# A change to a kernel

A Trainium2 kernel in raw Bass. Each change is traced through the code before it is run; then its result is given, and at the end why.

## The inputs

The reference program's inputs, by name, type and shape:

~~~text
L0_attn_x: float32 [16, 256, 256]
L0_attn_w_q: float32 [256, 256]
L0_attn_b_q: float32 [256]
L0_attn_w_k: float32 [256, 256]
L0_attn_b_k: float32 [256]
L0_attn_w_v: float32 [256, 256]
L0_attn_b_v: float32 [256]
L0_attn_w_g: float32 [256, 256]
L0_attn_b_g: float32 [256]
L0_attn_w_o: float32 [256, 256]
L0_attn_b_o: float32 [256]
L0_attn_gn_weight: float32 [256]
L0_attn_gn_bias: float32 [256]
L0_ffn_router_w: float32 [8, 256]
L0_ffn_gate_up_proj: float32 [8, 256, 1024]
L0_ffn_down_proj: float32 [8, 512, 256]
L0_ffn_shared_gate_w: float32 [256, 512]
L0_ffn_shared_up_w: float32 [256, 512]
L0_ffn_shared_down_w: float32 [512, 256]
~~~

## The kernel

This version passes the check below. Parts that the changes do not touch are left out, as marked.

~~~python
from contextlib import ExitStack
import numpy as np
import concourse.bass as bass
from concourse import mybir
F32 = mybir.dt.float32
F32R = mybir.dt.float32r
I32 = mybir.dt.int32
ALU = mybir.AluOpType
ACT = mybir.ActivationFunctionType
X = mybir.AxisListType.X
P = 128
SEQS, SEQ, D = 16, 256, 256
HEADS = 8
HD = D // HEADS
HALF = HD // 2
PAIRS = SEQS // 2
TOK = 2 * SEQ
TILES = TOK // P
NTILE = SEQS * SEQ // P
KT = D // P
EXPERTS, FF = 8, 512
FT = FF // P
# ... lines 23 to 26 left out
SEAT = 3
# ... lines 28 to 31 left out
def build(nc, x, w_q, b_q, w_k, b_k, w_v, b_v, w_g, b_g, w_o, b_o, gn_w, gn_b, router_w,
          gate_up, down, sh_gate, sh_up, sh_down, rotation, squares, token_seats, free_seats, out):
    ctx = ExitStack()
    with ctx:
        def scratch(name, shape, dt=F32):
            return nc.dram_tensor(name, shape, dt, kind="Internal").ap()
        def f32(ap):
# ... lines 39 to 45 stand in the diff
        sb = tensors(ctx)
        ident = sb("ident", [P, P])
        causal = sb("causal", [P, P])
        before = sb("before", [P, P])
# ... lines 50 to 52 left out
        minus_half = sb("minus_half", [P, TILES * HEADS])
# ... lines 54 to 76 left out
        seat = sb("seat", [P, RING, SEAT], I32)
        dest = sb("dest", [P, RING], I32)
        places = ExitStack()
        with places:
            p_sb = tensors(places)
            retT = p_sb("retT", [P, 2, TOK])
            y = p_sb("y", [P, TILES, D])
            yT = p_sb("yT", [P, 2, KT, TOK], F32R)
            x_res = p_sb("x_res", [P, TILES, D])
            x1T = p_sb("x1T", [P, 2, KT, TOK], F32R)
# ... lines 87 to 100 stand in the diff
        sb = tensors(ctx)
        w_dn = sb("w_dn", [P, EXPERTS, FT, D])
        w_gu = sb("w_gu", [P, EXPERTS, KT, 2 * FF])
# ... lines 104 to 160 left out
        duo = [ctx.enter_context(nc.psum_tensor(f"duo{i}", [P, 2, 512], F32)) for i in range(4)]
        sim_duo = (duo[1], duo[3], duo[0])
        def new(name):
            return ctx.enter_context(nc.semaphore(name))
        class sig:
            apart = new("apart")
            ident_in = new("ident_in")
            first_in = new("first_in")
# ... lines 169 to 179 left out
            xT_ps = new("xT_ps")
            xT_hi = new("xT_hi")
            xT_lo = new("xT_lo")
# ... lines 183 to 192 stand in the diff
            s_ps = new("s_ps")
            s_off = new("s_off")
            s_diag = new("s_diag")
# ... lines 196 to 211 left out
            z_ok = new("z_ok")
# ... lines 213 to 274 left out
        def at(value):
            return max(value, 0) if isinstance(value, int) else value
        def apart(eng):
            eng.sem_inc(sig.apart, 1)
        def has(i):
            return not isinstance(i, int) or 0 <= i < PAIRS
# ... lines 281 to 308 left out
        def one(t):
            return slice(t, t + 1) if isinstance(t, int) else bass.ds(t, 1)
        def spread(vector, n=D):
            return bass.AP(vector.tensor, 0, [[0, P], [1, n]])
        def over(ap, n):
            return bass.AP(ap.tensor, ap.offset, [list(ap.ap[0]), [0, n], *[list(a) for a in ap.ap[1:]]])
# ... lines 315 to 318 left out
        def _(sp):
            sp.dma_start(ident[:, :], squares[:, 0:P]).then_inc(sig.ident_in, 16)
# ... lines 321 to 327 stand in the diff
            sp.dma_start(raw_gu[:, 0, :, :], sh_gate.rearrange("(k p) n -> p k n", p=P)).then_inc(sig.raw_in, 16)
            sp.dma_start(raw_gu[:, 1, :, :], sh_up.rearrange("(k p) n -> p k n", p=P)).then_inc(sig.raw_in, 16)
            sp.dma_start(raw_d[:, :, :], sh_down.rearrange("(k p) n -> p k n", p=P)).then_inc(sig.raw_in, 16)
            sp.dma_start(raw_r[:, :], router_w).then_inc(sig.raw_in, 16)
            sp.dma_start(causal[:, :], squares[:, P:2 * P]).then_inc(sig.c_in, 16)
            sp.dma_start(before[:, :], squares[:, 2 * P:3 * P]).then_inc(sig.c_in, 16)
            sp.dma_start(ones[:, :], squares[:, 3 * P:4 * P]).then_inc(sig.c_in, 16)
            sp.dma_start(priority[:, :], squares[:, 4 * P:4 * P + EXPERTS]).then_inc(sig.c_in, 16)
            sp.dma_start(slot_no[:, :], squares[:, 4 * P + EXPERTS:4 * P + EXPERTS + SLOTS]).then_inc(sig.c_in, 16)
            o = 4 * P + EXPERTS + SLOTS
            sp.dma_start(region[:, :], squares[:, o:o + EXPERTS]).then_inc(sig.c_in, 16)
            sp.dma_start(start[:, TILES, :], squares[:, o:o + EXPERTS]).then_inc(sig.c_in, 16)
            sp.dma_start(seats[:, :, :], token_seats.rearrange("p (t c) -> p t c", c=SEAT)).then_inc(sig.c_in, 16)
# ... lines 341 to 343 left out
            sp.dma_start(seat_d, free_seats).then_inc(sig.free_out, 16)
# ... lines 345 to 348 left out
            def step(t):
# ... lines 350 to 361 left out
                if isinstance(t, int) and t == PAIRS:
# ... lines 363 to 368 left out
                if isinstance(t, int) and t == PAIRS + 1:
                    sp.wait_ge(sig.x1_out, 32 * PAIRS)
                    sp.wait_ge(sig.zs_ok, 2 * (PAIRS - 1))
                    down_in(7, 8)
                    sp.wait_ge(sig.gu_ps, 2 * FT * PAIRS)
# ... lines 374 to 397 stand in the diff
                sp.wait_ge(sig.zs_ok, at(2 * (p + 1)))
                sp.dma_start(tile_rows(xz_d[0:TOKENS, D:2 * D], p, TILES), zs[:, :, :]).then_inc(sig.zs_out, 16)
            pipeline(sp, step)
            def seat_load(s, r, u):
                if is_slot(s):
                    sp.wait_ge(sig.xz_in[r], at(16 * u))
                    apart(sp)
                    sp.wait_ge(sig.eh_ok, at(s - RING + 1))
                    apart(sp)
                    sp.wait_ge(sig.dest_ok, at(s - RING + 1))
                    apart(sp)
# ... lines 409 to 413 left out
            sp.wait_ge(sig.scat, 16 * NTILE)
# ... lines 415 to 424 left out
        def _(act):
# ... lines 426 to 443 left out
            nc.scalar.activation(wvg[:, 0, :, :], raw_vg[:, :, :], ACT.Copy)\
                .then_inc(sig.w_hi, 1)
            def step(t):
                if has(t - 1):
                    p = t - 1
                    for j in range(8):
                        act.wait_ge(sig.s_ps, at(8 * p + j + 1))
                        act.wait_ge(sig.av_ps, at(4 * p + j // 2 - 1))
                        nc.scalar.activation(sims[:, j % 4, :, 1, :], sim_duo[j % 3][:, :, P:2 * P], ACT.Copy)\
                            .then_inc(sig.s_off, 1)
                    for g in range(2):
                        act.wait_ge(sig.av_ps, at(4 * p + 3 + g))
                        act.wait_ge(sig.var_ok, at(2 * p))
                        nc.scalar.activation(retT[:, g, :], duo[2][:, g, :], ACT.Copy)\
# ... lines 458 to 472 stand in the diff
                    for k in range(KT):
                        act.wait_ge(sig.x1T_ps, at(p + 1))
                        act.wait_ge(sig.gu_ps, at(2 * FT * p))
                        act.wait_ge(sig.lgT_ps, at(p))
                        nc.scalar.activation(x1T[:, 0, k, :], duo[2][:, k, :], ACT.Copy)\
                            .then_inc(sig.x1T_hi, 1)
# ... lines 479 to 486 stand in the diff
                    act.wait_ge(sig.lg_ps, at(p))
                    nc.scalar.activation(lgT[:, :], duo[2][0:EXPERTS, 0, :], ACT.Copy).then_inc(sig.lgT_ok, 1)
# ... lines 489 to 528 left out
            def expert_hi(e):
                act.wait_ge(sig.egu_in[e], 16)
                nc.scalar.activation(w_gu_hi[:, e, :, :], w_gu[:, e, :, :], ACT.Copy).then_inc(sig.ew_hi, 1)
            def later_weights_hi():
                act.wait_ge(sig.raw_in, 16 * 5)
                nc.scalar.activation(wo[:, 0, :, :], raw_o[:, :, :], ACT.Copy).then_inc(sig.w_hi, 1)
                nc.scalar.activation(wsgu[:, :, 0, :, :], raw_gu[:, :, :, :], ACT.Copy).then_inc(sig.w_hi, 1)
                nc.scalar.activation(wsd[:, 0, :, :], raw_d[:, :, :], ACT.Copy).then_inc(sig.w_hi, 1)
# ... lines 537 to 547 stand in the diff
                nc.scalar.activation(hT[:, 0, j, :], h[:, j % 2, :], ACT.Copy)\
                    .then_inc(sig.h_hi, 1)
            pipeline(act, step)
# ... lines 551 to 554 left out
            for k in range(KT):
                act.wait_ge(sig.egu_in[EXPERTS - 1], 16)
                nc.scalar.activation(w_gu_hi[:, EXPERTS - 1, k, :], w_gu[:, EXPERTS - 1, k, :], ACT.Copy)\
                    .then_inc(sig.ew_hi, 1)
            def rows_hi(s):
                if is_slot(s):
                    act.wait_ge(sig.xsT_ps, at(s + 1))
                    act.wait_ge(sig.eg_ps, at(2 * s))
                    nc.scalar.activation(xsT[:, 0, :, :], duo[3][:, 0, 0:D].rearrange("p (k n) -> p k n", k=KT),
                                         ACT.Copy).then_inc(sig.xsT_hi, 1)
# ... lines 565 to 579 left out
        def _(pool):
            nc.gpsimd.memset(minus_half[:, :], -0.5).then_inc(sig.zero_ok, 1)
            nc.gpsimd.memset(minus_one[:, :], -1.0).then_inc(sig.zero_ok, 1)
            nc.gpsimd.memset(inv_e[:, :], float(np.exp(-1.0))).then_inc(sig.zero_ok, 1)
# ... lines 584 to 586 left out
                .then_inc(sig.zrow_out, 16)
            pool.dma_start(x1_d[TOKENS:TOKENS + 1, :], y[0:1, 0, :]).then_inc(sig.zrow_out, 16)
            pool.wait_ge(sig.c_in, at(16 * N_IN))
# ... lines 590 to 599 stand in the diff
                    pool.wait_ge(sig.var_ok, at(2 * p + 2))
                    apart(pool)
                    nc.gpsimd.tensor_scalar(var_e[:, :], var[:, :], EPS, None, ALU.add).then_inc(sig.eps_ok, 1)
                    pool.wait_ge(sig.eps_ok, at(p + 1))
                    pool.wait_ge(sig.rn_ok, at(2 * p))
                    for i in range(2):
                        half = slice(16 * i, 16 * i + 16)
                        nc.gpsimd.tensor_tensor(rstd[:, half], var_e[:, half], minus_half[:, half], ALU.pow)\
                            .then_inc(sig.rstd_ok, 1)
                    if not is_short(t):
                        for i in range(2):
                            two = y[:, 2 * i:2 * i + 2, :]
                            pool.wait_ge(sig.rn_ok, at(2 * p + i + 1))
                            nc.gpsimd.tensor_tensor(two, two, over(norm_w[:, :], 2), ALU.mult).then_inc(sig.y_w, 1)
                            pool.wait_ge(sig.y_w, at(2 * p + i + 1))
                            nc.gpsimd.tensor_tensor(two, two, over(norm_b[:, :], 2), ALU.add).then_inc(sig.y_b, 1)
# ... lines 616 to 620 left out
                    nc.gpsimd.tensor_tensor(x_res[:, :, :], x_res[:, :, :], over(bias_o[:, :], TILES),
                                            ALU.add).then_inc(sig.xb_ok, 1)
# ... lines 623 to 627 left out
                if has(t - 1):
# ... lines 629 to 631 left out
                    nc.gpsimd.tensor_scalar(ln_e[:, :], mv[:, :, 1], EPS, None, ALU.add).then_inc(sig.lne_ok, 1)
                    nc.gpsimd.tensor_tensor(nm[:, :], mv[:, :, 0], minus_one[:, :], ALU.mult).then_inc(sig.nm_ok, 1)
# ... lines 634 to 639 left out
                    nc.gpsimd.tensor_tensor(nmr[:, :], nm[:, :], ln_r[:, :], ALU.mult).then_inc(sig.nmr_ok, 1)
                if is_last(t):
                    expert_rest(1)
            def expert_rest(e):
                pool.wait_ge(sig.ew_hi, e + 1)
                nc.gpsimd.tensor_tensor(w_gu[:, e, :, :].bitcast(F32R), w_gu[:, e, :, :], f32(w_gu_hi[:, e, :, :]),
                                        ALU.subtract).then_inc(sig.ew_lo2, 1)
            def take_seats(p):
# ... lines 648 to 655 left out
                nc.gpsimd.tensor_scalar(powed1[:, :], powed[:, :], 1.0, None, ALU.add).then_inc(sig.pow1_ok, 1)
# ... lines 657 to 685 left out
            def slot_step(s, r, u):
                gather(s + 2, *ahead(r, u, 2))
                if is_slot(s - 1):
# ... lines 689 to 691 left out
                    nc.gpsimd.tensor_scalar(ln2_e[:, :], mv2[:, 1:2], EPS, None, ALU.add).then_inc(sig.lne2_ok, 1)
# ... lines 693 to 721 left out
        def _(dve):
# ... lines 723 to 729 left out
            dve.wait_ge(sig.first_in, 16 * 3)
# ... lines 731 to 736 left out
            v_heads = raw_vg[:, :, 0:D].rearrange("p k (h d) -> p k h d", d=HD)
            b_heads = bias_vg[:, 0:D].rearrange("p (h d) -> p h d", d=HD)
            nc.vector.tensor_reduce(mean_v[:, :, :], v_heads, X, ALU.add).then_inc(sig.center, 1)
            nc.vector.tensor_reduce(mean_b[:, :], b_heads, X, ALU.add).then_inc(sig.center, 1)
            dve.wait_ge(sig.center, at(2))
            for k in range(KT):
                nc.vector.scalar_tensor_tensor(out=v_heads[:, k], in0=each(mean_v[:, k, :], HD), scalar=-1.0 / HD,
                                               in1=v_heads[:, k], op0=ALU.mult, op1=ALU.add).then_inc(sig.center, 1)
            nc.vector.scalar_tensor_tensor(out=b_heads, in0=each(mean_b[:, :], HD), scalar=-1.0 / HD,
                                           in1=b_heads, op0=ALU.mult, op1=ALU.add).then_inc(sig.center, 1)
            dve.wait_ge(sig.w_hi, 2)
            nc.vector.tensor_tensor(wvg[:, 1, :, :], raw_vg[:, :, :], f32(wvg[:, 0, :, :]), ALU.subtract)\
                .then_inc(sig.w_lo, 1)
            def step(t):
# ... lines 751 to 759 stand in the diff
                if has(t - 2) and (has(t - 1) or has(t)):
                    statistics(t - 2)
                if isinstance(t, int) and t == PAIRS + 1:
                    expert_lo(0)
                if has(t):
# ... lines 765 to 780 stand in the diff
                        dve.wait_ge(sig.sq_ok, at(2 * p + i + 1))
                        dve.wait_ge(sig.eps_ok, at(p))
                        nc.vector.tensor_reduce(var[:, 16 * i:16 * i + 16],
                                                retT[:, i, :].rearrange("p (h d) -> p h d", d=HD), X, ALU.add)\
                            .then_inc(sig.var_ok, 1)
                if has(t - 2):
                    p = t - 2
                    for k in range(KT):
                        dve.wait_ge(sig.x1T_hi, at(KT * p + k + 1))
                        nc.vector.tensor_tensor(x1T[:, 1, k, :], duo[2][:, k, :], f32(x1T[:, 0, k, :]), ALU.subtract)\
                            .then_inc(sig.x1T_lo, 1)
# ... lines 792 to 808 stand in the diff
                    p = t - 1
                    if isinstance(p, int) and p == 0:
                        dve.wait_ge(sig.zrow_out, 32)
                    for i in range(2):
                        dve.wait_ge(sig.rstd_ok, at(2 * p + i + 1))
                        dve.wait_ge(sig.yT_ps, at(p))
                        nc.vector.tensor_tensor(
                            y[:, 2 * i:2 * i + 2, :].rearrange("p q (h d) -> p (q h) d", d=HD),
                            duo[3][:, i, :].rearrange("p (h d) -> p h d", d=HD),
                            each(rstd[:, 16 * i:16 * i + 16], HD), ALU.mult)\
                            .then_inc(sig.rn_ok, 1)
                        if is_short(t):
                            two = y[:, 2 * i:2 * i + 2, :]
                            dve.wait_ge(sig.rn_ok, 2 * p + i + 1)
                            nc.vector.tensor_tensor(two, two, over(norm_w[:, :], 2), ALU.mult).then_inc(sig.y_w, 1)
                            dve.wait_ge(sig.y_w, 2 * p + i + 1)
                            nc.vector.tensor_tensor(two, two, over(norm_b[:, :], 2), ALU.add).then_inc(sig.y_b, 1)
# ... lines 826 to 861 left out
            def expert_lo(e):
                dve.wait_ge(sig.ew_hi, e + 1)
                nc.vector.tensor_tensor(w_gu[:, e, :, :].bitcast(F32R), w_gu[:, e, :, :], f32(w_gu_hi[:, e, :, :]),
                                        ALU.subtract).then_inc(sig.ew_lo, 1)
# ... lines 866 to 878 left out
            def output_sum(p):
                for i in range(2):
                    dve.wait_ge(sig.o_ps, at(2 * p + i + 1))
                    dve.wait_ge(sig.xb_ok, at(p + 1))
                    nc.vector.tensor_tensor(
                        x_res[:, 2 * i:2 * i + 2, :], duo[0][:, i, :].rearrange("p (q n) -> p q n", q=2),
                        x_res[:, 2 * i:2 * i + 2, :], ALU.add)\
                        .then_inc(sig.z_ok, 1)
            def statistics(p):
                for q in range(TILES):
                    dve.wait_ge(sig.z_ok, at(2 * p + q // 2 + 1))
                    nc.vector.bn_stats(stats[:, q, :], x_res[:, q, :]).then_inc(sig.st_ok, 1)
                for q in range(TILES):
                    dve.wait_ge(sig.st_ok, at(TILES * p + q + 1))
                    apart(dve)
                    dve.wait_ge(sig.nm_ok, at(p))
                    apart(dve)
                    nc.vector.bn_aggr(mv[:, q, :], stats[:, q, :]).then_inc(sig.mv_ok, 1)
            def later_weights_lo():
                dve.wait_ge(sig.raw_in, 16 * 5)
                dve.wait_ge(sig.c_in, 16 * N_IN)
                for n, (lo_, raw_, hi_) in enumerate((
                        (wo[:, 1, :, :], raw_o[:, :, :], wo[:, 0, :, :]),
                        (wsgu[:, :, 1, :, :], raw_gu[:, :, :, :], wsgu[:, :, 0, :, :]),
                        (wsd[:, 1, :, :], raw_d[:, :, :], wsd[:, 0, :, :]),
                        (wr[:, 1, :, :], duo[2][:, 0, 0:KT * EXPERTS].rearrange("p (k e) -> p k e", k=KT),
# ... lines 905 to 915 stand in the diff
                    .then_inc(sig.h_lo, 1)
            def plan_slots():
                dve.wait_ge(sig.route, ROUTE * PAIRS)
                nc.vector.tensor_tensor(count[:, :], start[:, TILES, :], region[:, :], ALU.subtract).then_inc(sig.plan, 1)
                nc.vector.memset(zero[:, :], 0.0).then_inc(sig.plan, 1)
                dve.wait_ge(sig.plan, 2)
                nc.vector.tensor_scalar(count_up[:, :], count[:, :], float(P - 1), None, ALU.add).then_inc(sig.plan, 1)
# ... lines 923 to 928 left out
                nc.vector.tensor_tensor_scan(slot_end[:, :], slots_f[:, :], zero[:, :], 0.0, ALU.add, ALU.add)\
# ... lines 930 to 933 left out
                nc.vector.tensor_tensor(passed[:, :, :], each(slot_no[:, :], EXPERTS - 1),
                                        over(slot_end[:, 0:EXPERTS - 1], SLOTS), ALU.is_ge).then_inc(sig.plan, 1)
                dve.wait_ge(sig.plan, 8)
                nc.vector.tensor_reduce(slot_e[:, :], passed[:, :, :], X, ALU.add).then_inc(sig.plan, 1)
# ... lines 938 to 941 left out
                nc.vector.tensor_reduce(slot_r[:, :], skipped[:, :, :], X, ALU.add).then_inc(sig.plan, 1)
                dve.wait_ge(sig.plan, 11)
                nc.vector.scalar_tensor_tensor(out=slot_row[:, :], in0=slot_no[:, :], scalar=float(P), in1=slot_r[:, :],
                                               op0=ALU.mult, op1=ALU.add).then_inc(sig.plan, 1)
# ... lines 946 to 966 left out
            def find_seats(p):
# ... lines 968 to 975 left out
                nc.vector.tensor_tensor(spot[:, :, :], ranks, start[:, 0:TILES, :], ALU.add).then_inc(sig.route, 1)
                dve.wait_ge(sig.route, at(ROUTE * p + 11))
                dve.wait_ge(sig.hot_ok, at(p + 1))
                nc.vector.tensor_tensor(spot[:, :, :], spot[:, :, :], hot[:, :, :], ALU.mult).then_inc(sig.route, 1)
                dve.wait_ge(sig.route, at(ROUTE * p + 12))
                nc.vector.tensor_reduce(place[:, :], spot[:, :, :], X, ALU.add).then_inc(sig.route, 1)
# ... lines 982 to 987 left out
            for k in range(KT):
                dve.wait_ge(sig.ew_hi, EXPERTS + k)
                nc.vector.tensor_tensor(w_gu[:, EXPERTS - 1, k, :].bitcast(F32R), w_gu[:, EXPERTS - 1, k, :],
                                        f32(w_gu_hi[:, EXPERTS - 1, k, :]), ALU.subtract).then_inc(sig.ew_lo, 1)
            def rows_lo(s):
                if is_slot(s):
                    dve.wait_ge(sig.xsT_hi, at(s + 1))
                    nc.vector.tensor_tensor(xsT[:, 1, :, :], duo[3][:, 0, 0:D].rearrange("p (k n) -> p k n", k=KT),
                                            f32(xsT[:, 0, :, :]), ALU.subtract).then_inc(sig.xsT_lo, 1)
            def slot_step(s, r, u):
                if is_slot(s):
# ... lines 999 to 1001 left out
                    nc.vector.scalar_tensor_tensor(out=eh[:, :], in0=duo[r % 2][:, 1, :], scalar=f32(seat[:, r, :])[:, 2:3],
                                                   in1=e_act[:, :], op0=ALU.mult, op1=ALU.mult).then_inc(sig.eh_ok, 1)
                rows_lo(s + 1)
                if is_slot(s - 1):
# ... lines 1006 to 1018 left out
                    nc.vector.tensor_scalar(of[:, b % 2, :], of[:, b % 2, :], mv2[:, 0:1], ln2_r[:, :],
                                            ALU.subtract, ALU.mult).then_inc(sig.of_ok, 1)
# ... lines 1021 to 1024 left out
        def _(pe):
            mm = nc.tensor.matmul
            def three(out_, left, right, kt, start=True, stop=True):
                for k in range(kt):
                    for n, (a, b) in enumerate(PASSES):
                        last = mm(out_, left(a, k), right(b, k), start=start and k == 0 and n == 0,
                                  stop=stop and k == kt - 1 and n == len(PASSES) - 1)
                return last
            def x_transposes(t):
# ... lines 1034 to 1036 left out
                for k in range(KT):
                    for q in range(TILES):
                        last = nc.tensor.transpose(duo[3][:, k, q * P:(q + 1) * P], x_in[:, q, k * P:(k + 1) * P], ident[:, :])
                last.then_inc(sig.xT_ps, 1)
# ... lines 1041 to 1066 stand in the diff
                pe.wait_ge(sig.s_off, at(8 * p + 2 * a + 2))
                if a < 2:
                    pe.wait_ge(sig.zs_ok, at(2 * (p - 1)))
                for kb in range(2):
                    for i in range(4):
                        ring, half = (2 * a + i // 2) % 4, i % 2
                        lo = SEQ * b + P * kb
                        rhs = sims[:, ring, half, 0:2, :] if kb == 0 else sims[:, ring, half, 2:3, :]
                        last = mm(duo[2][HD * i:HD * (i + 1), g, lo:SEQ * (b + 1)],
                                  vg[:, 2 * b + kb, HD * (4 * g + i):HD * (4 * g + i + 1)],
                                  rhs.rearrange("p b q -> p (b q)"), start=(kb == 0), stop=(kb == 1),
                                  skip_group_check=True)
                last.then_inc(sig.av_ps, 1)
            def project(t, s):
                side, e = s // 2, s % 2
# ... lines 1082 to 1097 stand in the diff
                    values(t - 1, 3)
                if has(t):
                    for s in range(1, 4):
                        project(t, s)
                if has(t - 1):
                    p = t - 1
                    pe.wait_ge(sig.retT_ok, at(2 * (p + 1)))
                    pe.wait_ge(sig.s_diag, at(8 * t))
                    pe.wait_ge(sig.xT_lo, at(KT * (p + 2) if has(p + 1) else KT * (p + 1)))
                    for g in range(2):
                        for q in range(TILES):
                            last = nc.tensor.transpose(duo[3][:, q // 2, D * (q % 2) + P * g:D * (q % 2) + P * (g + 1)],
                                                       retT[:, g, q * P:(q + 1) * P], ident[:, :])
                    last.then_inc(sig.rn_ps, 1)
                if has(t - 2):
# ... lines 1113 to 1116 left out
                    for k in range(KT):
                        for q in range(TILES):
                            last = nc.tensor.transpose(duo[2][:, k, q * P:(q + 1) * P], x1_of(p)[:, q, k * P:(k + 1) * P],
                                                       ident[:, :])
                    last.then_inc(sig.x1T_ps, 1)
                if isinstance(t, int) and t == 0:
                    pe.wait_ge(sig.w_lo, 2)
                if has(t):
                    for q in range(TILES):
                        pe.wait_ge(sig.prod_ok, at(4 * t + q + 1))
                        three(duo[q // 2][:, q % 2, :], lambda part, k: xT[:, part, k, q * P:(q + 1) * P],
                              lambda part, k: wvg[:, part, k, :], KT).then_inc(sig.vg_ps, 1)
                if isinstance(t, int) and t == 0:
                    pe.wait_ge(sig.raw_in, 16 * 5)
                    for k in range(KT):
                        last = nc.tensor.transpose(duo[2][:, 0, k * EXPERTS:(k + 1) * EXPERTS], raw_r[:, k * P:(k + 1) * P],
                                                   ident[0:EXPERTS, 0:EXPERTS])
                    last.then_inc(sig.wrT_ps, 1)
# ... lines 1135 to 1137 left out
                if has(t - 2):
# ... lines 1139 to 1141 left out
                    three(duo[2][0:EXPERTS, 0, :], lambda part, k: wr[:, part, k, :],
                          lambda part, k: x1T[:, part, k, :], KT).then_inc(sig.lgT_ps, 1)
                    for j in range(FT):
                        if j == 2:
                            pe.wait_ge(sig.lgT_ok, at(p + 1))
                            apart(pe)
                            for q in range(TILES):
                                last = nc.tensor.transpose(duo[2][:, 1, q * EXPERTS:(q + 1) * EXPERTS],
                                                           lgT[:, q * P:(q + 1) * P], ident[0:EXPERTS, 0:EXPERTS])
                            last.then_inc(sig.lg_ps, 1)
# ... lines 1152 to 1160 left out
                        if j < 2:
                            if has(t):
                                pe.wait_ge(sig.vg_ok, at(TILES * (t + 1)))
                            if has(t - 1):
                                pe.wait_ge(sig.s_diag, at(8 * t))
                            pe.wait_ge(sig.z_ok, at(2 * (p + 1)))
# ... lines 1167 to 1182 left out
            def y_transposes(p):
                pe.wait_ge(sig.y_ok, at(2 * (p + 1)))
                pe.wait_ge(sig.rn_ok, at(2 * (p + 1)))
                for k in range(KT):
                    for q in range(TILES):
                        last = nc.tensor.transpose(duo[3][:, k, q * P:(q + 1) * P], y[:, q, k * P:(k + 1) * P], ident[:, :])
                last.then_inc(sig.yT_ps, 1)
            def shared_down(p):
                pe.wait_ge(sig.route, at(ROUTE * p + 11))
                def down_part(q, parts):
                    for f in parts:
                        last = three(duo[2][:, q // 2, D * (q % 2):D * (q % 2 + 1)],
# ... lines 1195 to 1211 left out
            def output(p):
# ... lines 1213 to 1218 left out
                pe.wait_ge(sig.s_diag, at(8 * (p + 1)))
                for q in range(TILES):
                    last = three(duo[0][:, q // 2, D * (q % 2):D * (q % 2 + 1)],
                                 lambda part, k: yT[:, part, k, q * P:(q + 1) * P],
                                 lambda part, k: wo[:, part, k, :], KT)
                    if q % 2:
                        last.then_inc(sig.o_ps, 1)
            pipeline(pe, step)
            def slot_transposes(s, r, u):
                if is_slot(s):
# ... lines 1229 to 1233 left out
                    for k in range(KT):
                        last = nc.tensor.transpose(duo[3][:, 0, k * P:(k + 1) * P], xz[:, r, k * P:(k + 1) * P], ident[:, :])
                    last.then_inc(sig.xsT_ps, 1)
# ... lines 1237 to 1241 left out
            def slot_step(s, r, u):
# ... lines 1243 to 1253 left out
                if is_slot(s - 1):
# ... lines 1255 to 1261 left out
                    for f in range(FT):
                        last = mm(duo[2][:, 1, 0:D], ehT[:, f, :], dn_flat[:, bass.ds(e * (FT * D) + f * D, D)],
                                  start=(f == 0), stop=(f == FT - 1))
                    last.then_inc(sig.ed_ps, 1)
                if is_slot(s):
                    pe.wait_ge(sig.eh_ok, at(s + 1))
                    pe.wait_ge(sig.ehT_ok, at(s))
                    for f in range(FT):
                        last = nc.tensor.transpose(duo[2][:, 0, f * P:(f + 1) * P], eh[:, f * P:(f + 1) * P], ident[:, :])
                    last.then_inc(sig.ehT_ps, 1)
# ... lines 1272 to 1277 left out
def tables():
    f = np.float32
    start, stop = f(0.0), f(1.0)
    xs_ = np.linspace(start, stop, HALF, dtype=f)
    theta = (f(1.0) / np.power(f(10000.0), xs_)).astype(f)
    angle = (np.arange(SEQ, dtype=f)[None, :] * theta[:, None]).astype(f).astype(np.float64)
# ... lines 1284 to 1293 stand in the diff
    squares[:, P:2 * P] = r[None, :] >= r[:, None]
    squares[:, 2 * P:3 * P] = r[:, None] < r[None, :]
    squares[:, 3 * P:4 * P] = 1.0
    squares[:, 4 * P:4 * P + EXPERTS] = EXPERTS - np.arange(EXPERTS)
    squares[:, 4 * P + EXPERTS:4 * P + EXPERTS + SLOTS] = np.arange(SLOTS)
    squares[:, 4 * P + EXPERTS + SLOTS:] = TOKENS * np.arange(EXPERTS)
    token_seats = np.zeros((P, NTILE, SEAT), np.int32)
    token_seats[:, :, 0:2] = (np.arange(NTILE)[None, :] * P + r[:, None])[:, :, None]
# ... lines 1302 to 1308 stand in the diff
        "L0_ffn_shared_up_w", "L0_ffn_shared_down_w"]
def kernel(**inputs):
# ... lines 1311 to 1314 left out
    def give(name, a):
        arrays[name] = a
# ... lines 1317 to 1322 stand in the diff
    args.append(nc.dram_tensor("out_rows", (TOKENS + P, D), F32, kind="ExternalOutput").ap())
    build(nc, *args)
    r = run_bass_kernel_spmd(nc, [arrays], core_ids=[0])
    return r.results[0]["out_rows"][:TOKENS].reshape(SEQS, SEQ, D)
~~~

## The check

Each version is built for the chip and then run in the instruction-level simulator with its race detector on. The run must end, and the outputs must be finite and agree with the reference within bounds. A version can fail by a data race, a semaphore race, a deadlock, NaN or inf, wrong values, a read of memory that it has not written, or a refusal by the build. The simulator fills memory that was never written with NaN and refuses most reads of bytes that still belong to an earlier tile.

## Change 1, to the kernel above

~~~diff
--- before.py
+++ after.py
@@ -39,7 +39,6 @@
             return ap.bitcast(F32)
         def tensors(stack):
             return lambda name, shape, dt=F32: stack.enter_context(nc.sbuf_tensor(name, shape, dt))
-        rot_d = scratch("rot_d", [2, 2, 2, P, TOK])
         x1_d = scratch("x1_d", [TOKENS + 1, D])
         xz_d = scratch("xz_d", [TOKENS + 1, 2 * D])
         seat_d = scratch("seat_d", [SEATS, SEAT], I32)
@@ -87,14 +86,16 @@
             x1 = p_sb("x1", [P, TILES, D])
             wqk = p_sb("wqk", [P, 2, 2, KT, D], F32R)
             wvg = p_sb("wvg", [P, 2, KT, 2 * D], F32R)
-            stack = [p_sb("stack_q", [96, HEADS, TOK], F32R),
-                     p_sb("stack_k", [96, HEADS, TOK], F32R)]
-            prod = p_sb("prod", [P, 2, 4, TOK])
+            turned = p_sb("turned", [P, 2, 2, TOK])
+            cross = p_sb("cross", [P, 2, 2, TOK])
+            swapped = p_sb("swapped", [P, 2, 2, TOK])
+            rot = p_sb("rot", [P, 8, SEQ])
+            spare = p_sb("spare", [P, 8 * TOK])
             vg = p_sb("vg", [P, TILES, 2 * D])
             xT = p_sb("xT", [P, 2, KT, TOK], F32R)
             sims = p_sb("sims", [P, 4, 2, 3, P])
             x_in = p_sb("x_in", [P, TILES, D])
-            rot = p_sb("rot", [P, 4, SEQ])
+            spare2 = p_sb("spare2", [P, 4 * SEQ])
             wo = p_sb("wo", [P, 2, KT, D], F32R)
             wsgu = p_sb("wsgu", [P, 2, 2, KT, FF], F32R)
             wsd = p_sb("wsd", [P, 2, FT, D], F32R)
@@ -183,10 +184,7 @@
             qk_ps = new("qk_ps")
             prod_ok = new("prod_ok")
             turned_ok = new("turned_ok")
-            split_hi = new("split_hi")
-            split_lo = new("split_lo")
-            rot_out = [new("rot_out_q"), new("rot_out_k")]
-            stack_in = new("stack_in")
+            swap_in = [new("swap_in_q"), new("swap_in_k")]
             vg_ps = new("vg_ps")
             vg_ok = new("vg_ok")
             gate_ok = new("gate_ok")
@@ -321,7 +319,7 @@
             sp.dma_start(x_in[:, :, :], tile_rows(x, 0, TILES)).then_inc(sig.xin, 16)
             sp.dma_start(bias_qk[:, 0, :], b_q.rearrange("(p two) -> p two", two=2)).then_inc(sig.first_in, 16)
             sp.dma_start(bias_qk[:, 1, :], b_k.rearrange("(p two) -> p two", two=2)).then_inc(sig.first_in, 16)
-            sp.dma_start(rot[:, :, :], rotation.rearrange("p (f n) -> p f n", f=4)).then_inc(sig.first_in, 16)
+            sp.dma_start(rot[:, :, :], rotation.rearrange("p (f n) -> p f n", f=8)).then_inc(sig.first_in, 16)
             sp.dma_start(bias_vg[:, 0:D], spread(b_v)).then_inc(sig.bias_in, 16)
             sp.dma_start(bias_vg[:, D:2 * D], spread(b_g)).then_inc(sig.bias_in, 16)
             sp.dma_start(raw_o[:, :, :], w_o.rearrange("(k p) n -> p k n", p=P)).then_inc(sig.raw_in, 16)
@@ -374,24 +372,14 @@
                     down_in(5, 7)
                 if has(t):
                     for side in range(2):
-                        sp.wait_ge(sig.split_hi, at(4 * t + 2 * side + 2))
+                        sp.wait_ge(sig.prod_ok, at(4 * t + 2 * side + 2))
                         apart(sp)
-                        sp.wait_ge(sig.split_lo, at(4 * t + 2 * side + 2))
-                        apart(sp)
-                        sp.wait_ge(sig.stack_in, at(192 * t))
-                        for part, places in enumerate((slice(1, 3), slice(0, 4, 3))):
-                            sp.dma_start(rot_d[side, part].rearrange("e p n -> p e n"), prod[:, side, places, :])\
-                                .then_inc(sig.rot_out[side], 16)
-                    for side in range(2):
-                        sp.wait_ge(sig.rot_out[side], at(32 * (t + 1)))
-                        apart(sp)
-                        sp.wait_ge(sig.s_ps, at(8 * t))
-                        for group, part in enumerate(((0, 1, 0), (0, 0, 1))[side]):
+                        sp.wait_ge(sig.turned_ok, at(2 * t + side - 1))
+                        for lo in range(0, P, HD):
                             for e in range(2):
-                                lo = HD * group + HALF * e
-                                sp.dma_start(f32(stack[side][lo:lo + HALF, :, :]),
-                                             rot_d[side, part, e].rearrange("(h i) n -> i h n", i=HALF))\
-                                    .then_inc(sig.stack_in, 16)
+                                sp.dma_start(swapped[lo + HALF * (1 - e):lo + HALF * (2 - e), side, :, :],
+                                             cross[lo + HALF * e:lo + HALF * (e + 1), side, :, :])\
+                                    .then_inc(sig.swap_in[side], 16)
                 if has(t - 2) and has(t - 1):
                     sums_out(t - 2)
             def sums_out(p):
@@ -458,15 +446,12 @@
                             .then_inc(sig.retT_ok, 1)
                 if has(t - 2) and has(t - 1):
                     first_norm(t - 2)
-                if has(t):
-                    split_hi(t, 0)
                 if has(t - 1):
                     for i in range(2):
                         act.wait_ge(sig.rn_ps, at(t))
                         nc.scalar.activation(retT[:, i, :], duo[3][:, i, :], ACT.Square, scale=float(HD) ** -0.5)\
                             .then_inc(sig.sq_ok, 1)
                 if isinstance(t, int) and t == 0:
-                    split_hi(t, 1)
                     later_weights_hi()
                 if has(t - 2):
                     p = t - 2
@@ -479,8 +464,6 @@
                 if isinstance(t, int) and t == PAIRS + 1:
                     act.wait_ge(sig.o_ps, 2 * PAIRS)
                     expert_hi(4)
-                if has(t) and not (isinstance(t, int) and t == 0):
-                    split_hi(t, 1)
                 if has(t - 2):
                     p = t - 2
                     act.wait_ge(sig.lgT_ps, at(p + 1))
@@ -537,11 +520,6 @@
                 act.wait_ge(sig.wrT_ps, 1)
                 nc.scalar.activation(wr[:, 0, :, :], duo[2][:, 0, 0:KT * EXPERTS].rearrange("p (k e) -> p k e", k=KT),
                                      ACT.Copy).then_inc(sig.w_hi, 1)
-            def split_hi(t, side):
-                for e in range(2):
-                    act.wait_ge(sig.turned_ok, at(4 * t + 2 * side + e + 1))
-                    nc.scalar.activation(prod[:, side, 1 + e, :].bitcast(F32R), prod[:, side, 3 * e, :], ACT.Copy)\
-                        .then_inc(sig.split_hi, 1)
             def h_hi(p, j):
                 act.wait_ge(sig.h_ok, at(FT * p + j + 1))
                 act.wait_ge(sig.dn_ps, at(2 * p))
@@ -590,10 +568,10 @@
             def step(t):
                 if has(t):
                     for side in range(2):
+                        pool.wait_ge(sig.swap_in[side], at(128 * (t + 1)))
+                        apart(pool)
                         pool.wait_ge(sig.prod_ok, at(4 * t + 2 * side + 2))
-                        nc.gpsimd.tensor_tensor(prod[:, side, 0, :], prod[:, side, 0, :], prod[:, side, 1, :],
-                                                ALU.subtract).then_inc(sig.turned_ok, 1)
-                        nc.gpsimd.tensor_tensor(prod[:, side, 3, :], prod[:, side, 3, :], prod[:, side, 2, :],
+                        nc.gpsimd.tensor_tensor(turned[:, side, :, :], turned[:, side, :, :], swapped[:, side, :, :],
                                                 ALU.add).then_inc(sig.turned_ok, 1)
                 if has(t - 1):
                     p = t - 1
@@ -751,9 +729,9 @@
                 if has(t - 1):
                     p = t - 1
                     for j in range(8):
-                        dve.wait_ge(sig.s_off, at(8 * p + j + 1))
+                        dve.wait_ge(sig.s_ps, at(8 * p + j + 1))
                         dve.wait_ge(sig.av_ps, at(4 * p + j // 2 - 1))
-                        src = sim_duo[j % 3][:, :, :].rearrange("p h (b q) -> p h b q", q=P)[:, :, 0::3, :]
+                        src = sim_duo[j % 3][:, :, :].rearrange("p h (b q) -> p h b q", q=P)[:, :, 0:3:2, :]
                         mask = bass.AP(causal[:, :].tensor, 0, [[P, P], [0, 2], [0, 2], [1, P]])
                         nc.vector.tensor_tensor(sims[:, j % 4, :, 0::2, :], src, mask, ALU.mult)\
                             .then_inc(sig.s_diag, 1)
@@ -765,16 +743,14 @@
                     for s in range(4):
                         side, e = s // 2, s % 2
                         dve.wait_ge(sig.qk_ps, at(4 * t + s + 1))
-                        dve.wait_ge(sig.rot_out[side], at(32 * t))
-                        for f in range(2):
-                            place_ = (0, 2)[f] if e == 0 else (3, 1)[f]
+                        dve.wait_ge(sig.swap_in[side], at(128 * t))
+                        for f, to in enumerate((turned, cross)):
                             last = nc.vector.scalar_tensor_tensor(
-                                out=prod[:, side, place_, :].rearrange("p (b n) -> p b n", b=2),
+                                out=to[:, side, e, :].rearrange("p (b n) -> p b n", b=2),
                                 in0=duo[side][:, e, :].rearrange("p (b n) -> p b n", b=2),
                                 scalar=bias_qk[:, side, e:e + 1],
-                                in1=over(rot[:, 2 * side + f, :], 2), op0=ALU.add, op1=ALU.mult)
+                                in1=over(rot[:, 4 * side + 2 * e + f, :], 2), op0=ALU.add, op1=ALU.mult)
                         last.then_inc(sig.prod_ok, 1)
-                    split_lo(t, 0)
                 if has(t - 1):
                     p = t - 1
                     for i in range(2):
@@ -792,17 +768,12 @@
                     if isinstance(t, int) and t == PAIRS + 1:
                         expert_lo(2)
                 if has(t):
-                    starting = isinstance(t, int) and t == 0
-                    if starting:
-                        split_lo(t, 1)
                     for q in range(TILES):
                         dve.wait_ge(sig.vg_ps, at(TILES * t + q + 1))
                         dve.wait_ge(sig.av_ps, at(4 * t))
                         dve.wait_ge(sig.gate_ok, at(TILES * t))
                         nc.vector.tensor_tensor(vg[:, q, :], duo[q // 2][:, q % 2, :], bias_vg[:, :], ALU.add)\
                             .then_inc(sig.vg_ok, 1)
-                    if not starting:
-                        split_lo(t, 1)
                 if isinstance(t, int) and t == 0:
                     later_weights_lo()
                 if has(t - 1):
@@ -905,11 +876,6 @@
                          wr[:, 0, :, :]))):
                     dve.wait_ge(sig.w_hi, n + 3)
                     nc.vector.tensor_tensor(lo_, raw_, f32(hi_), ALU.subtract).then_inc(sig.w_lo, 1)
-            def split_lo(t, side):
-                for e in range(2):
-                    dve.wait_ge(sig.split_hi, at(4 * t + 2 * side + e + 1))
-                    nc.vector.tensor_tensor(prod[:, side, 3 * e, :], prod[:, side, 3 * e, :], prod[:, side, 1 + e, :],
-                                            ALU.subtract).then_inc(sig.split_lo, 1)
             def h_lo(p, j):
                 dve.wait_ge(sig.h_hi, at(FT * p + j + 1))
                 nc.vector.tensor_tensor(hT[:, 1, j, :], h[:, j % 2, :], f32(hT[:, 0, j, :]), ALU.subtract)\
@@ -1041,26 +1007,28 @@
             pe.wait_ge(sig.ident_in, 16)
             x_transposes(0)
             pe.wait_ge(sig.w_lo, 1)
-            def similarities(p, j):
-                b, hp = j // 4, j % 4
-                if j == 0:
+            def similarities(p, quad):
+                b, g = quad // 2, quad % 2
+                if quad == 0:
                     pe.wait_ge(sig.vg_ok, at(TILES * (p + 1)))
                     pe.wait_ge(sig.sact_ok, at(FT * (p - 1)))
                     pe.wait_ge(sig.h_ok, at(FT * (p - 1)))
-                elif j == 1:
                     pe.wait_ge(sig.xT_lo, at(KT * (p + 2) if has(p + 1) else KT * (p + 1)))
                     pe.wait_ge(sig.yT_lo, at(KT * p))
-                elif j == 2:
-                    pe.wait_ge(sig.z_ok, at(2 * p))
                 else:
-                    pe.wait_ge(sig.s_diag, at(8 * p + j - 2))
-                for i in range(2):
-                    head = 2 * hp + i
-                    for kb in range(2):
-                        lo = SEQ * b + P * kb
-                        last = mm(sim_duo[j % 3][:, i, SEQ * kb:SEQ * (kb + 1)], stack[1][:, head, lo:lo + P],
-                                  stack[0][:, head, SEQ * b:SEQ * (b + 1)], start=True, stop=True)
-                last.then_inc(sig.s_ps, 1)
+                    if quad == 1:
+                        pe.wait_ge(sig.z_ok, at(2 * p))
+                    pe.wait_ge(sig.s_diag, at(8 * p + 2 * quad - 1))
+                    pe.wait_ge(sig.s_off, at(8 * p + 2 * quad - 1))
+                for kb in range(2):
+                    key = SEQ * b + P * kb
+                    for i in range(4):
+                        rows = slice(HD * i, HD * (i + 1))
+                        last = mm(sim_duo[(2 * quad + i // 2) % 3][:, i % 2, SEQ * kb:SEQ * kb + SEQ - P * kb],
+                                  turned[rows, 1, g, key:key + P], turned[rows, 0, g, key:SEQ * (b + 1)],
+                                  start=True, stop=True)
+                        if kb and i % 2:
+                            last.then_inc(sig.s_ps, 1)
             def values(p, a):
                 b, g = a // 2, a % 2
                 pe.wait_ge(sig.s_diag, at(8 * p + 2 * a + 2))
@@ -1082,16 +1050,17 @@
                 pe.wait_ge(sig.xT_hi, at(KT * (t + 1)))
                 pe.wait_ge(sig.xT_lo, at(KT * (t + 1)))
                 pe.wait_ge(sig.s_diag, at(8 * t - 2 + side))
-                three(duo[side][:, e, :], lambda part, k: wqk[:, side, part, k, e::2],
+                pe.wait_ge(sig.s_off, at(8 * t - 2 + side))
+                three(duo[side][:, e, :], lambda part, k: wqk[:, side, part, k, P * e:P * (e + 1)],
                       lambda part, k: xT[:, part, k, :], KT).then_inc(sig.qk_ps, 1)
             def step(t):
                 if has(t - 1):
                     p = t - 1
-                    pe.wait_ge(sig.stack_in, at(192 * (p + 1)))
-                    for j in range(8):
-                        similarities(p, j)
-                        if j in (3, 5, 7):
-                            values(p, (j - 3) // 2)
+                    pe.wait_ge(sig.turned_ok, at(2 * (p + 1)))
+                    for quad in range(4):
+                        similarities(p, quad)
+                        if quad:
+                            values(p, quad - 1)
                 if has(t):
                     project(t, 0)
                 if has(t - 1):
@@ -1284,10 +1253,13 @@
     gamma = (f(1.0) - np.exp(np.linspace(f(np.log(1 / 32)), f(np.log(1 / 64)), HEADS, dtype=f)).astype(f)).astype(f)
     n = np.arange(SEQ, dtype=np.float64)
     decay = gamma.astype(np.float64)[:, None] ** n[None, :]
-    rotation = np.zeros((HEADS, HALF, 4, SEQ))
-    for i, table in enumerate((np.cos(angle), np.sin(angle))):
-        rotation[:, :, i] = table[None] * decay[:, None]
-        rotation[:, :, 2 + i] = table[None] / decay[:, None] / np.sqrt(float(HD))
+    rotation = np.zeros((4, 2, HALF, 2, 2, 2, SEQ))
+    for group in range(2):
+        heads = decay[4 * group:4 * group + 4, None]
+        for e in range(2):
+            for i, table in enumerate((np.cos(angle), np.sin(angle) * (1 - 2 * e))):
+                rotation[:, e, :, 0, group, i] = table[None] * heads
+                rotation[:, e, :, 1, group, i] = table[None] / heads / np.sqrt(float(HD))
     r = np.arange(P)
     squares = np.zeros((P, 4 * P + EXPERTS + SLOTS + EXPERTS), f)
     squares[:, 0:P] = np.eye(P)
@@ -1302,7 +1274,7 @@
     free_seats = np.zeros((SEATS, SEAT), np.int32)
     free_seats[:, 0] = TOKENS
     free_seats[:, 1] = TOKENS + np.arange(SEATS) % P
-    return (rotation.reshape(P, 4 * SEQ).astype(f), squares, token_seats.reshape(P, NTILE * SEAT), free_seats)
+    return (rotation.reshape(P, 8 * SEQ).astype(f), squares, token_seats.reshape(P, NTILE * SEAT), free_seats)
 _INS = ["L0_attn_x", "L0_attn_w_q", "L0_attn_b_q", "L0_attn_w_k", "L0_attn_b_k", "L0_attn_w_v", "L0_attn_b_v",
         "L0_attn_w_g", "L0_attn_b_g", "L0_attn_w_o", "L0_attn_b_o", "L0_attn_gn_weight", "L0_attn_gn_bias",
         "L0_ffn_router_w", "L0_ffn_gate_up_proj", "L0_ffn_down_proj", "L0_ffn_shared_gate_w",
@@ -1317,6 +1289,10 @@
         args.append(nc.dram_tensor(name, a.shape, mybir.dt.from_np(a.dtype), kind="ExternalInput").ap())
     for name in _INS:
         a = np.ascontiguousarray(inputs[name])
+        if name in ("L0_attn_w_q", "L0_attn_w_k"):
+            a = np.ascontiguousarray(a.reshape(D, HEADS, HALF, 2).swapaxes(2, 3)).reshape(D, D)
+        if name in ("L0_attn_b_q", "L0_attn_b_k"):
+            a = np.ascontiguousarray(a.reshape(2, 4, HALF, 2).transpose(1, 3, 2, 0)).reshape(D)
         give(name, a.reshape(SEQS * SEQ, D) if name == "L0_attn_x" else a)
     for name, table in zip(("rotation", "squares", "token_seats", "free_seats"), tables()):
         give(name, table)
~~~

### Trace

1. Hunks in order.
 - `rot_d` leaves DRAM.
 - `stack` and `prod` give way to `turned`, `cross`, `swapped`, an 8-row `rot` and `spare`. The old `rot` place becomes `spare2`.
 - `split_hi`, `split_lo`, `rot_out` and `stack_in` go; `swap_in` has two semaphores.
 - SP loads the wider `rot` and moves halves from `cross` to `swapped`.
 - ACT loses `split_hi`. Pool does one add per side.
 - DVE's `s_diag` loop waits on `s_ps` instead of `s_off` and takes blocks `0:3:2`. The products go to `turned`/`cross`, and `split_lo` goes.
 - PE `similarities` works by quads on 32-row operands, `project` adds an `s_off` wait, and the step waits on `turned_ok`.
 - The tables, weights and biases are permuted on the host.

2. Space. The old stacks take 2 x 16 KiB and `prod` 16 KiB, 48 KiB in all. The new `turned`, `cross`, `swapped` and `rot` take 8 KiB each and `spare` 16 KiB, again 48 KiB. `spare2` is 4 KiB, as the old `rot` was. Later addresses do not move.

3. Does the later expert memory overlay live bytes? From the base of `places`, `w_dn` covers 0 to 32 KiB and `w_gu` 32 to 96 KiB. Experts 2 to 5 lie on 48 to 80 KiB, formerly the stacks and now `turned`, `cross`, `swapped`, `rot`. The stacks were last read by the last pair's similarities. The new four are last read there or upstream of it (`rot` by products, `cross` by DMA, `swapped` by Pool). The load waits for those experts are left out, but none names a removed semaphore. `spare` is never accessed.

4. Host layout. After `swapaxes(2, 3)` each head has 16 even columns and then 16 odd ones. `wqk[..., P * e:P * (e + 1)]` therefore takes heads 4e to 4e+3, so `e` is now the group. The bias `reshape(2, 4, HALF, 2).transpose(1, 3, 2, 0)` flattens to partition (head, parity, i) with the group innermost, which matches `"(p two) -> p two"`. The rotation index is 4·side + 2·group + i, as in `rot[:, 4 * side + 2 * e + f, :]`. The even row gets x_e·cos plus the swapped −x_o·sin; the odd row gets x_o·cos plus x_e·sin. The signs are right.

5. Swap counts. Four `lo` times two `e` is 8 DMAs, 128 per side and trip. Pool waits `128 * (t + 1)`: 128 at t=0, 512 at t=3, 1024 at t=7. A full total is needed, so a partial count cannot pass it. The next trip's DMAs need `prod_ok`, which DVE grants only after `128 * t`. `swapped` is rewritten after `turned_ok` 2t+side−1, exactly the previous trip's add on that side. `cross` is rewritten after `swap_in` at 128t.

6. Can DVE overwrite `turned` while PE still reads it? DVE waits `qk_ps` 4t+1. `project(t, 0)` follows all four quads of pair t−1 in PE order, and matmuls complete in program order by the Trainium skill's TensorE page. The reads are finished.

7. Does Pool's new wait on SP make a cycle? Before swap t+1, SP ends step t with `zs_ok` 2(t−1). PE step t+1 already waits the same value in `values(t, 0)`, before `project(t + 1, 0)` and so before the `prod_ok` that Pool needed anyway. That edge adds no cycle. The head of SP's step is left out.

8. Are the 32-row matmuls legal? Row tiles start at 0, 32, 64, 96 on both operands, both F32. For quad 0, i=0..3 write duo[1] bank 0, duo[1] bank 1, duo[3] bank 0, duo[3] bank 1. Different row tiles thus go to different banks; `kb` 0 and 1 repeat the same row tile in the same bank. Quad 1 puts tiles 2 and 3 in duo[1], but after `s_diag` and `s_off` 8p+1. The PSUM hazard of two row tiles in one bank does not arise.

9. Widths. kb=0 writes columns 0 to 255 and kb=1 columns 256 to 383. DVE blocks 0 and 2 are the two diagonals and ACT's `P:2 * P` is block 1. All were written. `s_ps` is incremented at kb=1, i=1 and i=3: eight per pair.

10. Slot reuse. Quad 2 uses rings 1, 2 after count 8p+3 (j=0..2 read); quad 3 uses 0, 1 after 8p+5. `project` side 0 waits 8t−2 on both semaphores (j=5, duo[0]), side 1 8t−1 (j=6, duo[1]). Later users waiting only on `s_diag` stand behind `values(t-1, 3)`, which waits `s_off` 8p+8. PE writes are ordered after both readers.

11. Are the two readers ordered with each other? ACT, for j, waits `sig.s_ps` at 8p+j+1 and `av_ps`, then reads `sim_duo[j % 3][:, :, P:2 * P]`. DVE formerly waited `s_off` 8p+j+1, so it read after ACT had finished. It now reads `dve.wait_ge(sig.s_ps, at(8 * p + j + 1))` and the same `av_ps`, then takes `sim_duo[j % 3]` blocks 0 and 2. At p=0, j=0 both become ready when `s_ps` reaches 1, and both access duo[1], banks 0 and 1, all 128 partitions. The columns are disjoint, but the banks and quadrants are the same.

12. Does anything else separate them? `av_ps` is the same wait on both sides, and PE's new `s_off` waits order later writes, not the two reads for one j. For j=4 at a middle pair, both start on `s_ps` 8p+5 and `av_ps` 4p+1; for j=7, on 8p+8 and 4p+2. No edge runs between ACT and DVE for one j. The Trainium skill's PSUM page says two engines on one bank and quadrant collide even when both only read, at disjoint columns too. Elsewhere in the printed code paired ACT and DVE reads of a bank are chained, as `x1T_lo` behind `x1T_hi`.

13. Weighing. Arithmetic, counts, layout and reuse hold. The fault is the dropped `s_off` wait: unordered ACT and DVE reads of the same PSUM banks, from the first pair on and for every j. Whether the detector reports a read against a read is the remaining doubt, since the bytes do not overlap and the values would be right. The left-out head of SP's step is a lesser one. The forecast is a PSUM bank conflict in the similarity reads.

Verdict before the run: it fails with a data race (chance of passing: 38 in 100).

### Result

The version failed with a data race.

~~~text
PsumBankConflict: PSUM bank conflict (core 0): DVE READ(duo1) and the earlier Activation READ(duo1) both use PSUM bank 2, partitions 0-31, and nothing orders them: the earlier instruction is Activation instruction #19 and engine DVE is only synchronized with Activation instructions through #18.
Prior Instruction I-610 : ACT Activation wait:S[av_ps]>=0 out=[dt.float32@sims_set+128:[[3072, 128], [384, 2], [1, 128]]] in=[dt.float32@duo1_set+128:[[1024, 128], [512, 2], [1, 128]], 0, 1, 0] func=ActivationFunctionType.Copy  update:S[s_off]++1
Current Instruction I-2085 : DVE TensorTensor wait:S[av_ps]>=0 out=[dt.float32@sims_set:[[3072, 128], [384, 2], [256, 2], [1, 128]]] in=[dt.float32@duo1_set:[[1024, 128], [256, 4], [1, 128]], dt.float32@causal_set:[[128, 128], [0, 2], [0, 2], [1, 128]]] op=AluOpType.mult  update:S[s_diag]++1
~~~

## Trying a fix

Step 11 found it. ACT's I-610 writes `sims` at offset 128 and DVE's I-2085 at offset 0; both read `duo1` under `av_ps` >= 0, so j = 0 of pair 0. DVE knows Activation only through #18, and #19 increments `s_off`. Its dropped wait must return.

~~~diff
--- before.py
+++ after.py
@@ -730,5 +730,5 @@
                     p = t - 1
                     for j in range(8):
-                        dve.wait_ge(sig.s_ps, at(8 * p + j + 1))
+                        dve.wait_ge(sig.s_off, at(8 * p + j + 1))
                         dve.wait_ge(sig.av_ps, at(4 * p + j // 2 - 1))
                         src = sim_duo[j % 3][:, :, :].rearrange("p h (b q) -> p h b q", q=P)[:, :, 0:3:2, :]
~~~

`s_off` 8p+j+1 puts each DVE read after ACT's read of the same banks and, through ACT's `s_ps` wait, after the matmuls. ACT's loop waits on PE only, and PE's quads ask for counts up to 8p+5, which earlier quads supply, so no cycle appears. No space or count changes. The remaining risk is a fault that the first stop hid, in the 32-row matmuls, the swap DMAs or the left-out lines. Chance of passing: 85 in 100.

The patched version passed the check.

The run confirms that restoring the `s_off` wait is enough for the check; the patched version was not run on a chip. The patch cures the fault: DVE's read for each j now follows ACT's copy of the same banks. It gives up the overlap of those two reads, the part of the change that was the fault. The rest of the change stays. The printed code shows no other place to mend.

## Why change 1 failed

The rule, from the Trainium skill's PSUM page, goes by bank and 32-partition quadrant, not by address: ScalarE and VectorE may not access one bank and quadrant at once, reads included. Before the change, DVE's wait on `sig.s_off` kept its read behind ACT's copy for the same j.

The hazard is real on trn2: the page reports a ScalarE read against a VectorE read raising `PSUM_COLLISION`, with colliding readers mostly getting wrong data. This kernel on a chip: not run.

The trace in hindsight. The forecast before the run was right. Steps 11 and 12 decided it, by setting the two equal waits side by side and finding no edge between ACT and DVE for one j. The result settles the doubt left in step 13: the checker does report a read against a read in one bank. That step's "the values would be right" goes too far for a chip, where colliding reads can return wrong data although their bytes do not overlap.

Steps 3 and 7 rested partly on left-out lines. The patched version passed with the row tiles, the swap DMAs and the memory layout of the change as they were.

To carry over. When a change moves one of two PSUM readers onto the producer's semaphore, check whether the old wait also kept ScalarE and VectorE apart in that bank and quadrant; disjoint columns do not separate them.
